# A change to a kernel

A Trainium2 kernel in raw Bass. Each change is traced through the code before it is run; then its result is given, and at the end why.

## The inputs

From the reference program:

~~~python
kernel_name = 'mk_flamingo_gated_d2_seqx_r8_a7bb2d'
~~~

The reference program's inputs, by name, type and shape:

~~~text
x: float32 [64, 64, 256]
ctx_2048: float32 [64, 64, 256]
g_xattn: float32 [2]
g_ffn: float32 [2]
L0_xattn_q_w: float32 [256, 2048]
L0_xattn_q_b: float32 [2048]
L0_xattn_k_w: float32 [256, 2048]
L0_xattn_k_b: float32 [2048]
L0_xattn_v_w: float32 [256, 2048]
L0_xattn_v_b: float32 [2048]
L0_xattn_ki_w: float32 [256, 2048]
L0_xattn_ki_b: float32 [2048]
L0_xattn_vi_w: float32 [256, 2048]
L0_xattn_vi_b: float32 [2048]
L0_xattn_o_w: float32 [2048, 256]
L0_xattn_o_b: float32 [256]
L0_xattn_nq_s: float32 [2048]
L0_xattn_nkt_s: float32 [2048]
L0_xattn_nki_s: float32 [2048]
L0_ffn_W: float32 [256, 256]
L0_ffn_b: float32 [256]
L0_ffn_lora_A: float32 [8, 16, 256]
L0_ffn_lora_B: float32 [8, 256, 16]
L0_ffn_gate_w: float32 [8, 256]
L0_ffn_gate_b: float32 [8]
L1_ffn_A: float32 [8, 64, 256]
L1_ffn_Bw: float32 [8, 256, 64]
L1_ffn_Wg: float32 [8, 256]
~~~

## The kernel

This version passes the check below. Parts that the changes do not touch are left out, as marked.

~~~python
from contextlib import ExitStack
import concourse.bass as bass
from concourse import mybir
F32 = mybir.dt.float32
F32R = mybir.dt.float32r
I32 = mybir.dt.int32
ALU = mybir.AluOpType
ACT = mybir.ActivationFunctionType
AXX = mybir.AxisListType.X
P = 128
BATCH, SEQ, D = 64, 64, 256
H, HD = 16, 128
INNER = H * HD
PAIRS = H // 2
DC = D // P
NT = 4
GT = NT * P
NG = BATCH * SEQ // GT
E0, R0 = 8, 16
E1, R1 = 8, 64
K0 = 2
C0, C1 = E0 * R0, E1 * R1
CT1 = C1 // P
B_NT = 2 * NT
M0 = C0 + E0 + D
# ... lines 26 to 32 left out
        self.sem, self.per = sem, per
# ... lines 34 to 38 left out
class Chain:
    def __init__(self, eng, sem):
        self.eng, self.sem, self.base, self.n = eng, sem, 0, 0
# ... lines 42 to 48 left out
    def link(self, ins):
        self.mark(ins)
        self.wait()
def rsqrt_guess(dve, chain, y, t, v):
    chain.link(dve.tensor_scalar(t.bitcast(I32), v.bitcast(I32), 1, None, ALU.logical_shift_right))
    chain.link(dve.tensor_scalar(y.bitcast(I32), t.bitcast(I32), -1.0, float(RSQRT_SEED), ALU.mult, ALU.add))
def rsqrt_newton(dve, chain, y, t, v, steps):
    for _ in range(steps):
        chain.link(dve.tensor_tensor(t, y, y, ALU.mult))
        chain.link(dve.scalar_tensor_tensor(out=t, in0=t, scalar=-0.5, in1=v, op0=ALU.mult, op1=ALU.mult))
        chain.link(dve.scalar_tensor_tensor(out=y, in0=t, scalar=1.5, in1=y, op0=ALU.add, op1=ALU.mult))
def moments(dve, chain, moment, var_eps, stats):
# ... lines 61 to 63 left out
    chain.link(dve.tensor_scalar(var_eps, moment[:, :, 1], LN_EPS, None, ALU.add))
def is_body(b, n):
    return isinstance(b, int) and b == n
def identity(pool, sem, ident):
    pool.memset(ident, 0.0).then_inc(sem, 1)
    pool.wait_ge(sem, 1)
    pool.affine_select(out=ident, in_=ident, compare_op=ALU.not_equal, fill=1.0, base=0,
                       pattern=[[-1, P]], channel_multiplier=1).then_inc(sem, 1)
IDENT_READY = 2
BSQ_READY = 2
PREP_USES = 2 + 2 * 10
TURN_BANKS = 4
TURN_LAG, ATT_LAG, OUT_LAG = 2, 3, 4
POINTS = "abcde"
LOWS = 4
def three(pe, out, lhs, rhs, start, stop, **kw):
    for n, (a, b) in enumerate(((0, 0), (0, 1), (1, 0))):
        last = pe.matmul(out, lhs[a], rhs[b], start=start and n == 0, stop=stop and n == 2, **kw)
    return last
def layers(nc, stack, x, ctx, g_xattn, g_ffn, q_w, q_b, ki_w, ki_b, vi_w, vi_b, o_w, o_b, nq_s, nki_s,
           lora_w, b0, lora_a, lora_b, gate_w, gate_b, exp_a, exp_b, wg1, out, v_dram, o_dram, c_dram):
    x_t = x.rearrange("b s d -> (b s) d").rearrange("(g t p) d -> g p t d", g=NG, p=P)
    c_t = ctx.rearrange("b s d -> (b s) d").rearrange("(g t p) d -> g p t d", g=NG, p=P)
    c_pairs = ctx.rearrange("(g q t b) s d -> t q g b s d", g=NG, q=2, t=2)
    out_t = out.rearrange("b s d -> (b s) d").rearrange("(g t p) d -> g p t d", g=NG, p=P)
    def sb(name, shape, dt=F32):
        return stack.enter_context(nc.sbuf_tensor(name, shape, dt))
    def both(name, shape):
        return sb(name + "_hi", shape, F32R), sb(name + "_lo", shape, F32R)
    def sem(name):
        return stack.enter_context(nc.semaphore(name))
# ... lines 95 to 101 stand in the diff
    bias0 = sb("bias0", [P, D])
    gbias = sb("gbias", [P, E0])
    prefer = sb("prefer", [P, NT, E0])
    vecs = sb("vecs", [P, 5 * H])
    qscale = sb("qscale", [P, H])
    qbias = sb("qbias", [P, H])
    bsq = sb("bsq", [P, 2, H])
    beta = sb("beta", [P, 2])
    gram = sb("gram", [P, 2, DC, D + 1])
    w_hi = {n: sb(f"{n}_hi", [P, DC, INNER], F32R) for n in "qk"}
    w_lo = {n: sb(f"{n}_lo", [P, DC, INNER], F32R) for n in "qk"}
    sv = sb("sv", [P, 2, 2, DC, 2 * HD], F32R)
    so = sb("so", [P, 2, 2, 2, D], F32R)
    xin = sb("xin", [P, NT, D])
    cin = sb("cin", [P, NT, D])
    xs = sb("xs", [P, DC, GT])
    cs = sb("cs", [P, DC, GT])
    xres = sb("xres", [P, NT, D])
    stats = sb("stats", [P, NT, 6])
# ... lines 121 to 126 left out
    sums_b = sb("sums_b", [P, 2 * NT])
    rqk = sb("rqk", [P, 2 * NT])
    nqk_t = sb("nqk_t", [P, 2 * NT])
    least = sb("least", [P, NT])
    rsum = sb("rsum", [P, NT])
    rinv = sb("rinv", [P, NT])
    with ExitStack() as early:
        raw = [early.enter_context(nc.sbuf_tensor(f"raw{i}", [P, INNER], F32)) for i in range(4)]
    xt_hi, xt_lo = both("xt", [P, DC, GT])
    ct_hi, ct_lo = both("ct", [P, DC, GT])
    v_sb = sb("v_sb", [P, 2, NT, 2 * HD])
    k_sb = sb("k_sb", [P, 2, GT])
    q_sb = sb("q_sb", [P, GT])
    logit = sb("logit", [P, NT, SEQ])
    expo = sb("expo", [P, NT, SEQ])
    prob = sb("prob", [P, NT, SEQ])
    rr = sb("rr", [P, 2, NT, SEQ])
    pt = sb("pt", [P, 2, 2, P])
# ... lines 145 to 151 stand in the diff
    m0t = both("m0t", [P, DC, M0])
    b0t = both("b0t", [P, D])
    a1t = both("a1t", [P, DC, C1])
    g1t = both("g1t", [P, DC, E1])
    b1t = both("b1t", [P, CT1, D])
    with ExitStack() as early:
        vraw = early.enter_context(nc.sbuf_tensor("vraw", [P, DC, INNER], F32))
    with ExitStack() as early:
        raw_w0 = early.enter_context(nc.sbuf_tensor("raw_w0", [P, DC, D], F32))
        raw_a0 = early.enter_context(nc.sbuf_tensor("raw_a0", [P, D], F32))
        raw_b0 = early.enter_context(nc.sbuf_tensor("raw_b0", [P, 2, E0, R0], F32))
        raw_a1 = early.enter_context(nc.sbuf_tensor("raw_a1", [P, CT1, D], F32))
        raw_b1 = early.enter_context(nc.sbuf_tensor("raw_b1", [P, 2, E1, R1], F32))
        raw_g = early.enter_context(nc.sbuf_tensor("raw_g", [E0, 2, D], F32))
    x2 = sb("x2", [P, NT, D])
    with ExitStack() as early:
        xn = early.enter_context(nc.sbuf_tensor("xn", [P, NT, D], F32))
    hm = sb("hm", [P, 2, C1])
    x2t = both("x2t", [P, DC, GT])
    with ExitStack() as early:
        oraw = early.enter_context(nc.sbuf_tensor("oraw", [P, H, D], F32))
    cin2 = sb("cin2", [P, NT, D])
    ct = sb("ctf", [P, DC, GT])
    with ExitStack() as early:
        xa = early.enter_context(nc.sbuf_tensor("xa", [P, NT, C0 + E0], F32))
        xg = early.enter_context(nc.sbuf_tensor("xg", [P, NT, C0], F32))
        xgt = (early.enter_context(nc.sbuf_tensor("xgt_hi", [P, GT], F32R)),
               early.enter_context(nc.sbuf_tensor("xgt_lo", [P, GT], F32R)))
    with ExitStack() as early:
        hmt = (early.enter_context(nc.sbuf_tensor("hmt_hi", [P, 2, CT1, P], F32R)),
               early.enter_context(nc.sbuf_tensor("hmt_lo", [P, 2, CT1, P], F32R)))
# ... lines 183 to 185 left out
    var_eps2 = sb("var_eps2", [P, NT])
    ntmp2 = sb("ntmp2", [P, NT])
    rstd2 = sb("rstd2", [P, NT])
    shift2 = sb("shift2", [P, NT])
    lg0 = sb("lg0", [P, NT, E0])
    work = sb("work", [P, NT, E0])
    pick = [sb(f"pick{i}", [P, NT, E0]) for i in range(2)]
    top = sb("top", [P, 2, NT])
    best = sb("best", [P, NT])
    gexp = sb("gexp", [P, NT])
    gw = sb("gw", [P, 2, NT])
    gates = sb("gates", [P, NT, E0])
    csum = sb("csum", [P, NT])
    lg1 = sb("lg1", [P, NT, E1])
    ex1 = sb("ex1", [P, NT, E1])
    coef = sb("coef", [P, NT, E1])
    gt = sb("gt", [E1, GT])
    banks = [stack.enter_context(nc.psum_tensor(f"bank{i}", [P, 512], F32)) for i in range(8)]
# ... lines 204 to 209 stand in the diff
    s_obias = sem("s_obias")
    s_tanh = sem("s_tanh")
    s_raw = [sem(f"s_raw{i}") for i in range(4)]
    s_first = sem("s_first")
    s_whi = sem("s_whi")
    s_wlo = sem("s_wlo")
    s_prep = sem("s_prep")
    s_prepev = sem("s_prepev")
    s_ptzero = sem("s_ptzero")
    s_chain = sem("s_chain")
    s_vraw = sem("s_vraw")
    s_oraw = sem("s_oraw")
    s_vhi = sem("s_vhi")
    s_vlo = sem("s_vlo")
    s_ohi = sem("s_ohi")
    s_olo = sem("s_olo")
    s_vkept = [sem(f"s_vkept{i}") for i in range(2)]
    s_okept = [sem(f"s_okept{i}") for i in range(2)]
# ... lines 228 to 244 left out
    rk_full = signal("rk_full", 1)
# ... lines 246 to 327 left out
    for (name, i, _, read), bank in FIRST:
        HOME[name, i, 0] = banks[bank], newest[bank]
        newest[bank] = read, 0, i
    for b in range(NG):
        for name, i, part, read in SIDE:
            if part in parts_of(b):
                bank = 6 + count % 2
                HOME[name, i, b + GROUP[part]] = banks[bank], newest[bank]
                newest[bank], count = (read, b + GROUP[part], i), count + 1
# ... lines 337 to 348 left out
    for g, uses, where in END:
        for (name, i, _, read), bank in zip(uses, where):
            HOME[name, i, g] = banks[bank], newest[bank]
# ... lines 352 to 368 left out
    late_uses = [
        ([(raw_w0[:, o, c * P:(c + 1) * P], P, c * D + o * P) for c in range(DC) for o in range(2)],
         [(c * D, D, [t[:, c, C0 + E0:M0] for t in m0t]) for c in range(DC)]),
        ([(raw_a0[:, c * P:(c + 1) * P], P, c * C0) for c in range(DC)]
         + [(raw_g[:, w, c * P:(c + 1) * P], E0, DC * C0 + (w * DC + c) * E0) for w in range(2) for c in range(DC)],
         [(c * C0, C0, [t[:, c, 0:C0] for t in m0t]) for c in range(DC)]
         + [(DC * C0 + c * E0, E0, [t[:, c, C0:C0 + E0] for t in m0t]) for c in range(DC)]
         + [(DC * C0 + DC * E0, DC * E1, [t[:, :, :].rearrange("p c e -> p (c e)") for t in g1t])]),
# ... lines 377 to 380 left out
        *[([(raw_b1[:, o, 2 * k:2 * k + 2, :].rearrange("p e r -> p (e r)"), P, (k - k0) * D + o * P)
            for k in (k0, k0 + 1) for o in range(2)],
           [(0, 2 * D, [t[:, k0:k0 + 2, :].rearrange("p k d -> p (k d)") for t in b1t])])
# ... lines 384 to 388 left out
    AFF_AT = {(11, "b"): 0, (11, "d"): 1, (12, "b"): 2, (12, "d"): 3}
    ATT_AT = {(13, "b"): 0, (13, "d"): 1}
    CHOICE_AT = {"xn3": (14, "d"), ("xt3", 0): (H, "b"), ("xt3", 1): (H, "d"), "gt": (H + 1, "b"),
                 "lg": (H + 1, "d"), "choice": (H + 1, "e"), "ex1": (H + 2, "a"), "scale": (H + 2, "a")}
    LAST_CHOICE_AT = {"xn3": (14, "d"), ("xt3", 0): (15, "b"), ("xt3", 1): (15, "c"), "gt": (15, "e")}
    def choice_at(b, h, p, name):
        if "S" in parts_of(b) and (LAST_CHOICE_AT if b == LAST else CHOICE_AT).get(name) == (h, p):
            return [b - 1]
        return [b - 2] if "T" in parts_of(b) and CHOICE_AT.get(name) == (h + H, p) else []
    LATE_AT = {(14, "c"): 0, (14, "d"): 1, (14, "e"): 2, (15, "a"): 3, (15, "b"): 4, (15, "c"): 5, (15, "d"): 6}
    def v_half(buf, p, part):
        return buf[:, p % 2, part, :, :]
    def by_batch(v):
        return v.rearrange("p (q t b n) -> p q b t n", q=2, t=2, b=2)
    def keys(t, b):
        at = (t // 2 * 4 + b * 2 + t % 2) * SEQ
        return slice(at, at + SEQ)
    def attention_bank(g, h):
# ... lines 407 to 412 stand in the diff
        return pt[t * SEQ:(t + 1) * SEQ, :, :, t * SEQ:(t + 1) * SEQ]
    block = stack.enter_context(nc.Block())
    @block.sync
    def _(sp):
        def view(t, g):
            return t[g] if isinstance(g, int) else t[bass.ds(g, 1)].rearrange("g p t d -> p (g t) d")
        def load_inputs(g):
            gr_read.wait(sp, g - 1, 2 * NT - 1)
            sp.dma_start(xin[:, :, :], view(x_t, g)).then_inc(xin_in.sem, 16)
            for t in range(2):
                for q in range(2):
                    part = c_pairs[t, q]
                    part = part[g:g + 1] if isinstance(g, int) else part[bass.ds(g, 1)]
                    sp.dma_start(cin[t * SEQ:(t + 1) * SEQ, 2 * q:2 * q + 2, :],
                                 part.rearrange("g b s d -> s (g b) d")).then_inc(cin_in.sem, 16)
        def pair(buf, p):
            return buf[:, p % 2].rearrange("p a b n -> p (a b n)").bitcast(F32)
        def keep_values(p):
# ... lines 431 to 440 left out
        def fetch_outputs(b, p):
            sp.wait_ge(o_full.sem, o_full.count(b, 2 * p - 3))
            if is_body(b, 1):
                sp.wait_ge(s_okept[p % 2], 16 * PAIRS // 2)
            sp.dma_start(pair(so, p), o_dram[p]).then_inc(so_in[p % 2].sem, 16)
        def load_late():
# ... lines 447 to 457 left out
            for n, v in enumerate((gate_w, wg1)):
# ... lines 459 to 465 left out
        def load_context(g):
            if is_body(g, 0):
# ... lines 468 to 484 left out
        def body(b):
            for h in range(1, H, 2):
# ... lines 487 to 489 left out
                elif not is_body(b, NG - 1):
                    fetch_values(b, (h + 3 - H) // 2, h)
                if h == 7 and not is_body(b, 1):
                    store(b - 2)
                if h == 9 and not is_body(b, NG - 1):
# ... lines 495 to 502 left out
        for j, v in enumerate((q_b, nq_s, nki_s, ki_b, vi_b)):
# ... lines 504 to 525 left out
                    keep_context(1)
                if h == 13:
                    load_inputs(2)
            elif h:
                if h // 2 + 1 < PAIRS:
                    keep_values(h // 2 + 1)
                if h == H - 4:
                    load_late()
            if h >= H - 3 and h % 2:
                fetch_values(0, (h + 3 - H) // 2, h)
        load_context(0)
        body(1)
        for b in range(2, NG - 1):
            body(b)
        body(NG - 1)
        store(NEXT)
        store_half(LAST, 0)
        store_half(LAST, 1)
        out_sent.wait(sp, LAST, 31)
# ... lines 545 to 553 stand in the diff
            pool.wait_ge(xres_in.sem, xres_in.count(b, 15))
            for t in range(NT):
                last = pool.tensor_tensor(xres[:, t, :], xres[:, t, :], obias[:, :], ALU.add)
            last.then_inc(xres_ready.sem, 1)
        def with_mixture_bias(s):
            pool.wait_ge(xn1_ready.sem, xn1_ready.count(s, 0))
            if s == LAST:
                pool.wait_ge(xn_half[0], 1)
            for t in range(NT):
                last = pool.tensor_tensor(xres[:, t, :], xres[:, t, :], bias0[:, :], ALU.add)
            last.then_inc(x1b_ready.sem, 1)
        def with_context_sum(s):
            pool.wait_ge(xn2_ready.sem, xn2_ready.count(s, 0))
            if s == LAST:
                pool.wait_ge(xn_half[1], 1)
            pool.wait_ge(csum_ready.sem, csum_ready.count(s, 0))
            for t in range(NT):
                x = tokens(s)[:, t, :]
                last = pool.tensor_tensor(x, x, csum[:, t:t + 1].to_broadcast([P, D]), ALU.add)
            last.then_inc(x2c_ready.sem, 1)
        def body(b):
            with_mixture_bias(b - 1)
            with_context_sum(b - 1)
            if not is_body(b, NG):
# ... lines 578 to 585 left out
    def _(act):
# ... lines 587 to 662 left out
        def mixture_rows(s, t):
            act.wait_ge(xa_full.sem, xa_full.count(s, t))
            act.activation(xa[:, t, :], bank_of("xa", t, s)[:, 0:C0 + E0], ACT.Copy).then_inc(xa_ready.sem, 1)
# ... lines 666 to 668 left out
        def gated_high(s):
            act.wait_ge(xg_full.sem, xg_full.count(s, 0))
            act.activation(xgt[0][:, :], bank_of("xg", 0, s)[:, :], ACT.Copy).then_inc(xgt_hi_ready.sem, 1)
        def affinity(s, j):
            act.wait_ge(aff_full.sem, aff_full.count(s, j))
            act.activation(th[:, j, :, :].rearrange("p c d -> p (c d)"), bank_of("aff", j, s)[:, :], ACT.Tanh,
                           scale=0.5 * float(SEQ) ** -0.5).then_inc(th_ready.sem, 1)
# ... lines 676 to 690 left out
        def choice_share(b, h, p):
            for e in choice_at(b, h, p, "xn3"):
                later_normalise(e, 2, x2, xn3_ready)
            for j in range(2):
                for e in choice_at(b, h, p, ("xt3", j)):
                    turned(e, "xt3", j, xt3_full, x2t[0], xt3_hi_ready)
# ... lines 697 to 700 left out
        def share(b, h, p):
# ... lines 702 to 712 left out
            if "S" in parts:
                if at == (5, "e"):
                    later_normalise(s, 0, xres, xn1_ready)
                if at == (6, "c"):
                    turned(s, "xt1", 0, xt1_full, x2t[0], xt1_hi_ready)
                if at == (6, "d"):
                    turned(s, "xt1", 1, xt1_full, x2t[0], xt1_hi_ready)
# ... lines 720 to 742 left out
        def step(b, h):
# ... lines 744 to 755 left out
            if main:
                project(b, h, 1)
                if h == H - 1 and not is_body(b, NG - 1):
                    split_context(b + 1)
            share(b, h, "d")
            if main:
                project(b, h, 2)
                if h == H - 1 and not is_body(b, NG - 1):
                    split_tokens(b + 1)
            share(b, h, "e")
        def end():
            later_normalise(LAST, 0, xres, xn1_ready, (2, 3))
            for j in range(2):
                turned(LAST, "xt1", j, xt1_full, x2t[0], xt1_hi_ready)
# ... lines 770 to 779 left out
            for j in range(2):
                turned(LAST, "xt3", j, xt3_full, x2t[0], xt3_hi_ready)
# ... lines 782 to 821 left out
    def _(pe):
        def turn_weight(n, c, f):
            i, j = 2 * n + c, TURN_BANKS * c + f
# ... lines 825 to 830 left out
            if i > 0:
                pe.wait_ge(s_prepev, 2 + 10 * n + j - TURN_BANKS + 1 if c else 2 + TURN_BANKS + f + 1)
            b = banks[f]
            for k in range(4):
                h = 4 * f + k
                last = pe.transpose(b[:, k * P:(k + 1) * P], raw[i][:, h * P:(h + 1) * P], ident[:, :])
            last.then_inc(s_prep, 1)
        def gram_matrix(n, f):
            pe.wait_ge(s_prepev, 2 + 10 * n + TURN_BANKS + f + 1)
            for c in range(DC):
                for h in range(4 * f, 4 * f + 4):
                    last = pe.matmul(banks[TURN_BANKS + c][:, c * P:D + 1], wt[:, h, c * P:(c + 1) * P],
# ... lines 843 to 851 left out
        def transposes(b, t):
            g, dst = b + 1, take("tr", t, b + 1)
            if t == 0:
                pe.wait_ge(xn_ready.sem, xn_ready.count(g, 0))
                pe.wait_ge(cin_in.sem, cin_in.count(g, 63))
                split_lo.wait(pe, g - 1, 1)
            for n, src in enumerate((xin, cin)):
                for c in range(DC):
                    last = pe.transpose(dst[:, (2 * n + c) * P:(2 * n + c + 1) * P], src[:, t, c * P:(c + 1) * P],
                                        ident[:, :])
            last.then_inc(tr_full.sem, 1)
        def gram_products(b, t):
            g = b + 1
            pe.wait_ge(tr_read.sem, tr_read.count(g, t))
            for n, src in enumerate((xs, cs)):
                dst = take("gr", 2 * t + n, g)
                for c in range(DC):
                    last = pe.matmul(dst[:, c * P:D + 1], src[:, c, t * P:(t + 1) * P],
                                     gram[:, n, c, c * P:D + 1], start=c == 0, stop=c == DC - 1)
            last.then_inc(gr_full.sem, 1)
# ... lines 872 to 879 stand in the diff
                pj_read.wait(pe, g, 3 * H - 2)
            else:
                ao_ready.wait(pe, g, h - 2 if (g, h) == (LAST, H - 1) else h - 1)
            bank = attention_bank(g, h)
            for q in range(2):
                last = pe.transpose(bank[:, q * P:(q + 1) * P],
                                    prob[:, 2 * q:2 * q + 2, :].rearrange("p t l -> p (t l)"), ident[:, :])
            last.then_inc(pt_full.sem, 1)
        def attend(g, h):
            for half in pt_ready:
                pe.wait_ge(half.sem, half.count(g, h))
            pe.wait_ge(pj_read.sem, pj_read.count(g, 3 * (h + 1 - h % 2) + 1))
            dst = by_batch(attention_bank(g, h)[:, :])
            for q in range(2):
                for i in range(2):
                    last = pe.matmul(dst[:, q, i], v_sb[:, (h // 2) % 2, 2 * q + i, (h % 2) * HD:(h % 2 + 1) * HD],
                                     pt[:, q, i, :], start=True, stop=True)
            last.then_inc(pv_full.sem, 1)
        def scores(g, h):
# ... lines 899 to 906 left out
        def output(g, h):
            p = (h % H) // 2
            if is_body(g, 1 if h < 0 else 0):
# ... lines 910 to 925 left out
        def values(g, h):
            b, p = bank_for(g, 3 * h + 1), h // 2
            if is_body(g, 0):
# ... lines 929 to 948 left out
        def turned(s, name, j, src, full):
            dst = take(name, j, s)
            for t in range(2):
                for c in range(DC):
                    last = pe.transpose(dst[:, (t * DC + c) * P:(t * DC + c + 1) * P],
                                        src[:, 2 * j + t, c * P:(c + 1) * P], ident[:, :])
            last.then_inc(full.sem, 1)
        def mixture_rows(s, t):
            dst, cols, n = take("xa", t, s), slice(t * P, (t + 1) * P), C0 + E0 if s == LAST else M0
            pe.wait_ge(xt1_ready.sem, xt1_ready.count(s, t // 2))
            for c in range(DC):
                last = three(pe, dst[:, 0:n], [v[:, c, cols] for v in x2t], [v[:, c, 0:n] for v in m0t],
                             start=c == 0, stop=c == DC - 1)
            last.then_inc(xa_full.sem, 1)
        def gated_rows(s):
            dst = take("xg", 0, s)
            pe.wait_ge(xg_ready.sem, xg_ready.count(s, 0))
            for t in range(NT):
                last = pe.transpose(dst[:, t * P:(t + 1) * P], xg[:, t, :], ident[:, :])
            last.then_inc(xg_full.sem, 1)
        def mixture_base(dst, t):
            for c in range(DC):
                three(pe, dst[:, t % 2 * D:(t % 2 + 1) * D], [v[:, c, t * P:(t + 1) * P] for v in x2t],
                      [v[:, c, C0 + E0:M0] for v in m0t], start=c == 0 and t % 2 == 0, stop=False, skip_group_check=True)
        def mixture_lora(s, dst, t):
            return three(pe, dst[:, t % 2 * D:(t % 2 + 1) * D], [v[:, t * P:(t + 1) * P] for v in xgt],
# ... lines 975 to 1006 left out
        def turned_gates(s):
            dst = take("gt", 0, s)
            pe.wait_ge(xt3_ready.sem, xt3_ready.count(s, 1))
            for c in range(DC):
                last = three(pe, dst[0:E1, :], [v[:, c, :] for v in g1t], [v[:, c, :] for v in x2t],
                             start=c == 0, stop=c == DC - 1)
            last.then_inc(gt_full.sem, 1)
        def gate_logits(s):
            dst = take("lg", 0, s)
            pe.wait_ge(gt_ready.sem, gt_ready.count(s, 0))
            for t in range(NT):
                last = pe.transpose(dst[:, t * E1:(t + 1) * E1], gt[:, t * P:(t + 1) * P], ident[0:E1, 0:E1])
            last.then_inc(lg_full.sem, 1)
        def expert_rows(s, t):
            dst, cols = take("h", t, s), slice(t * P, (t + 1) * P)
            for c in range(DC):
                last = three(pe, dst[:, :], [v[:, c, cols] for v in x2t], [v[:, c, :] for v in a1t],
                             start=c == 0, stop=c == DC - 1)
            last.then_inc(h_full.sem, 1)
        def expert_turned(s, t):
            dst, rows = take("hm", t, s), chosen(s, t)
            pe.wait_ge(hm_ready.sem, hm_ready.count(s, t))
            for k in range(CT1):
                last = pe.transpose(dst[:, k * P:(k + 1) * P], rows[:, k * P:(k + 1) * P], ident[:, :])
            last.then_inc(hm_full.sem, 1)
        def expert_out(s, j, tiles=(0, 1)):
            dst = take("y", j, s)
            for t in tiles:
                pe.wait_ge(hmt_ready.sem, hmt_ready.count(s, 2 * j + t))
                for k in range(CT1):
                    last = three(pe, dst[:, t * D:(t + 1) * D], [v[:, k, :] for v in turned_rows(s, 2 * j + t)],
                                 [v[:, k, :] for v in b1t], start=k == 0, stop=k == CT1 - 1)
            if tiles[-1] == 1:
                last.then_inc(y_full.sem, 1)
        def late_turned(u):
# ... lines 1042 to 1044 left out
            for src, rows, at in late_uses[u][0]:
                last = pe.transpose(dst[:, at:at + rows], src, ident[0:rows, 0:rows])
# ... lines 1047 to 1114 left out
            if main and (b, h) != (0, 0):
                project(b, h, 0)
            share(b, h, "b")
            if (b, h) == (0, 1):
                norms(-1)
                gr_read.wait(pe, 0, 2 * NT - 1)
            if live(b, h - 1):
                scores(b, h - 1)
            if live(b, h - TURN_LAG):
                prob_transpose(b, h - TURN_LAG)
            share(b, h, "c")
            if main:
                values(b, h)
            share(b, h, "d")
            if main:
                project(b, h, 2)
            share(b, h, "e")
        def awake(bank, n):
            for _ in range(n):
# ... lines 1134 to 1140 stand in the diff
            pe.wait_ge(scales[0].sem, scales[0].count(LAST, 0))
            awake(take("xt1", 0, LAST), 3)
            pe.wait_ge(xn_half[0], 1)
            turned(LAST, "xt1", 0, xn, xt1_full)
            pe.wait_ge(xn1_ready.sem, xn1_ready.count(LAST, 0))
            turned(LAST, "xt1", 1, xn, xt1_full)
            awake(take("xa", 0, LAST), 4)
            for t in range(NT):
                mixture_rows(LAST, t)
            for t in range(NT):
                expert_turned(NEXT, t)
            dst = [take("lora", j, LAST) for j in range(2)]
            for t in range(NT):
                mixture_base(dst[t // 2], t)
            gated_rows(LAST)
            awake(take("aff", 0, LAST), 5)
            pe.wait_ge(xgt_ready.sem, xgt_ready.count(LAST, 0))
            for t in range(NT):
                last = mixture_lora(LAST, dst[t // 2], t)
# ... lines 1160 to 1177 left out
            turned(LAST, "xt3", 1, xn, xt3_full)
            awake(take("gt", 0, LAST), 4)
            turned_gates(LAST)
            expert_rows(LAST, 0)
            gate_logits(LAST)
            expert_rows(LAST, 1)
            expert_rows(LAST, 2)
            expert_turned(LAST, 0)
            expert_rows(LAST, 3)
            expert_turned(LAST, 1)
            expert_out(LAST, 0, (0,))
            expert_turned(LAST, 2)
            expert_out(LAST, 0, (1,))
            expert_turned(LAST, 3)
            expert_out(LAST, 1)
        pe.wait_ge(s_ident, IDENT_READY)
        pe.wait_ge(s_ones, 1)
        warm(8)
# ... lines 1196 to 1202 stand in the diff
            turn_weight(0, 0, f)
        turn_weight(0, 1, 0)
        for f in range(4):
            if f < 3:
                turn_weight(0, 1, f + 1)
            gram_matrix(0, f)
        transposes(-1, 0)
        transposes(-1, 1)
        for f in range(4):
            turn_weight(1, 0, f)
        transposes(-1, 2)
        transposes(-1, 3)
        turn_weight(1, 1, 0)
        for f in range(4):
            if f < 3:
                turn_weight(1, 1, f + 1)
            gram_matrix(1, f)
        pe.wait_ge(s_wlo, LOWS)
# ... lines 1221 to 1249 left out
    def _(dve):
        chain = Chain(dve, s_chain)
        use = [0]
        def prepared(bank):
            use[0] += 1
            dve.wait_ge(s_prep, use[0])
            return banks[bank]
# ... lines 1257 to 1262 left out
        def low_part(i):
            n, c = "qk"[i // 2], i % 2
            dve.wait_ge(s_whi, i + 1)
            dve.tensor_tensor(w_lo[n][:, c, :], raw[i][:, :], w_hi[n][:, c, :].bitcast(F32),
                              ALU.subtract).then_inc(s_wlo, 1)
        def value_low(p):
            dve.wait_ge(s_vhi, p + 1)
            dve.tensor_tensor(v_half(sv, p, 1), vraw[:, :, 2 * p * HD:2 * (p + 1) * HD],
                              v_half(sv, p, 0).bitcast(F32), ALU.subtract).then_inc(s_vlo, 1)
        def output_low(p):
            dve.wait_ge(s_ohi, p + 1)
            dve.tensor_tensor(v_half(so, p, 1), oraw[:, 2 * p:2 * p + 2, :], v_half(so, p, 0).bitcast(F32),
                              ALU.subtract).then_inc(s_olo, 1)
        def gram_copies(n):
            b = prepared(TURN_BANKS)
            dve.tensor_copy(gram[:, n, 0, 0:P], b[:, 0:P])
            dve.tensor_scalar(gram[:, n, 0, P:D + 1], b[:, P:D + 1], 2.0, None, ALU.mult).then_inc(s_prepev, 1)
            b = prepared(TURN_BANKS + 1)
            dve.tensor_copy(gram[:, n, 1, P:D], b[:, P:D])
            dve.tensor_scalar(gram[:, n, 1, D:D + 1], b[:, D:D + 1], 2.0, None, ALU.mult).then_inc(s_prepev, 1)
# ... lines 1283 to 1290 left out
        def tile_scales():
            rsqrt_newton(dve, chain, rstd[:, :], nt_t[:, :], var_eps[:, :], 3)
            dve.scalar_tensor_tensor(out=shift[:, :], in0=moment[:, :, 0], scalar=-1.0, in1=rstd[:, :],
                                     op0=ALU.mult, op1=ALU.mult).then_inc(scales_ready.sem, 1)
        def gram_sums(g, t):
            dve.wait_ge(gr_full.sem, gr_full.count(g, t))
            if t > 0:
                dve.wait_ge(gr_read.sem, gr_read.count(g, 2 * t - 1))
            for n, src in enumerate((xin, cin)):
                b = bank_of("gr", 2 * t + n, g)
                dve.tensor_tensor_reduce(gram_j[:, n, :], b[:, 0:D], src[:, t, :], 1.0, b[:, D:D + 1], ALU.mult,
                                         ALU.add, sums[:, n * NT + t:n * NT + t + 1]).then_inc(gr_read.sem, 1)
        def square_norms(g):
            dve.wait_ge(gr_read.sem, gr_read.count(g, 2 * NT - 1))
            for n in range(2):
                half = slice(n * NT, (n + 1) * NT)
                chain.mark(dve.tensor_scalar(sums_b[:, half], sums[:, half], beta[:, n:n + 1],
                                             1.0 / INNER, ALU.add, ALU.mult))
            chain.wait()
# ... lines 1310 to 1319 stand in the diff
            b = bank_of("rk", 0, g)
            for t in range(NT):
                for i in range(2):
                    rows = slice(i * SEQ, (i + 1) * SEQ)
                    last = dve.tensor_scalar(rr[rows, g % 2, t, :], b[rows, keys(t, i)],
                                             rqk[rows, t:t + 1], -float(HD) ** -0.5, ALU.mult, ALU.mult)
            last.then_inc(rr_ready.sem, 1)
        def split(g, n):
            lo, hi, src = ((ct_lo, ct_hi, cs), (xt_lo, xt_hi, xs))[n]
            dve.wait_ge(split_hi.sem, split_hi.count(g, n))
            dve.tensor_tensor(lo[:, :, :], src[:, :, :], hi[:, :, :].bitcast(F32),
                              ALU.subtract).then_inc(split_lo.sem, 1)
        def prob_copy(g, h):
            dve.wait_ge(pt_full.sem, pt_full.count(g, h))
            dve.tensor_copy(pt_part(1), turned_probs(g, h, 1)).then_inc(pt_ready[1].sem, 1)
        def attn_lo(g, h):
            v = 4 * H + h % H
            dve.wait_ge(ao_hi_ready.sem, ao_hi_ready.count(g, h))
            hi, lo = attention_parts(g, h)
            dve.scalar_tensor_tensor(out=lo[:, :], in0=attention_bank(g, h)[:, :], scalar=vecs[:, v:v + 1],
                                     in1=hi[:, :].bitcast(F32), op0=ALU.add,
                                     op1=ALU.subtract).then_inc(ao_ready.sem, 1)
        def logits(g, h):
# ... lines 1343 to 1345 left out
            chain.link(dve.tensor_tensor(logit[:, :, :], at_ps[:, 0:NT * SEQ].rearrange("p (t l) -> p t l", t=NT),
                                         rr[:, (g - (h < 0)) % 2, :, :], ALU.mult))
            dve.tensor_reduce(least[:, :], logit[:, :, :], AXX, ALU.min).then_inc(l_ready.sem, 1)
        def probabilities(g, h):
            dve.wait_ge(e_ready.sem, e_ready.count(g, h))
            chain.link(dve.reciprocal(rinv[:, :], rsum[:, :]))
            dve.tensor_tensor(prob[:, :, :], expo[:, :, :], rinv[:, :].unsqueeze(2).to_broadcast([P, NT, SEQ]),
                              ALU.mult).then_inc(p_ready.sem, 1)
        def first_residual(g, i):
# ... lines 1355 to 1358 left out
            dve.scalar_tensor_tensor(out=rows, in0=o_ps[i][:, :], scalar=tg[:, 0:1], in1=rows,
                                     op0=ALU.mult, op1=ALU.add).then_inc(x1_ready.sem, 1)
        def wide(v):
            return v.unsqueeze(2).to_broadcast([P, NT, E0])
# ... lines 1363 to 1369 left out
        def later_scales(s, n):
            rsqrt_newton(dve, chain, rstd2[:, :], ntmp2[:, :], var_eps2[:, :], 3)
            dve.scalar_tensor_tensor(out=shift2[:, :], in0=moment2[:, :, 0], scalar=-1.0, in1=rstd2[:, :],
                                     op0=ALU.mult, op1=ALU.mult).then_inc(scales[n].sem, 1)
        def turned_low(s, name, j, hi_ready, ready):
            dve.wait_ge(hi_ready.sem, hi_ready.count(s, j))
            hi, lo = [feature_major(v, j) for v in x2t]
            dve.tensor_tensor(lo, token_major(bank_of(name, j, s)), hi.bitcast(F32), ALU.subtract).then_inc(ready.sem, 1)
        def mixture_base(s, t):
# ... lines 1379 to 1381 left out
            dve.scalar_tensor_tensor(out=xres[:, t, :], in0=bank_of("xa", t, s)[:, C0 + E0:M0], scalar=tg[:, 2:3],
                                     in1=xres[:, t, :], op0=ALU.mult, op1=ALU.add).then_inc(base_ready.sem, 1)
        def mixture_logits(s):
            dve.wait_ge(xa_ready.sem, xa_ready.count(s, NT - 1))
            chain.link(dve.tensor_tensor(lg0[:, :, :], xa[:, :, C0:C0 + E0],
                                         gbias[:, :].unsqueeze(1).to_broadcast([P, NT, E0]), ALU.add))
        def first_of_largest(values, top, pick):
            chain.link(dve.tensor_reduce(top, values, AXX, ALU.max))
            chain.link(dve.tensor_tensor(work[:, :, :], values, wide(top), ALU.is_ge))
            chain.link(dve.tensor_tensor(work[:, :, :], work[:, :, :], prefer[:, :, :], ALU.mult))
            chain.link(dve.tensor_reduce(best[:, :], work[:, :, :], AXX, ALU.max))
            chain.link(dve.tensor_tensor(pick, work[:, :, :], wide(best[:, :]), ALU.is_equal))
        def mixture_choice(s):
            mixture_logits(s)
            first_of_largest(lg0[:, :, :], top[:, 0, :], pick[0][:, :, :])
            chain.link(dve.scalar_tensor_tensor(out=lg0[:, :, :], in0=pick[0][:, :, :], scalar=-BIG,
                                                in1=lg0[:, :, :], op0=ALU.mult, op1=ALU.add))
            first_of_largest(lg0[:, :, :], top[:, 1, :], pick[1][:, :, :])
            dve.tensor_tensor(best[:, :], top[:, 1, :], top[:, 0, :], ALU.subtract).then_inc(gap_ready.sem, 1)
        def mixture_weights(s):
            dve.wait_ge(gexp_ready.sem, gexp_ready.count(s, 0))
            chain.link(dve.tensor_scalar(gw[:, 1, :], gexp[:, :], 1.0, None, ALU.add))
            chain.link(dve.reciprocal(gw[:, 0, :], gw[:, 1, :]))
            chain.link(dve.tensor_tensor(gw[:, 1, :], gexp[:, :], gw[:, 0, :], ALU.mult))
            for k in range(K0):
                chain.mark(dve.tensor_tensor(pick[k][:, :, :], pick[k][:, :, :], wide(gw[:, k, :]), ALU.mult))
            chain.wait()
            chain.link(dve.tensor_tensor(gates[:, :, :], pick[0][:, :, :], pick[1][:, :, :], ALU.add))
            dve.tensor_tensor(xg[:, :, :].rearrange("p t (e r) -> p t e r", r=R0),
                              xa[:, :, 0:C0].rearrange("p t (e r) -> p t e r", r=R0),
                              gates[:, :, :].unsqueeze(3).to_broadcast([P, NT, E0, R0]),
                              ALU.mult).then_inc(xg_ready.sem, 1)
        def gated_low(s):
            dve.wait_ge(xgt_hi_ready.sem, xgt_hi_ready.count(s, 0))
            dve.tensor_tensor(xgt[1][:, :], bank_of("xg", 0, s)[:, :], xgt[0][:, :].bitcast(F32),
                              ALU.subtract).then_inc(xgt_ready.sem, 1)
        def residual(s, name, j, full, gate, src, ready):
            dve.wait_ge(full.sem, full.count(s, j))
            new, old = [v[:, 2 * j:2 * j + 2, :].rearrange("p t d -> p (t d)") for v in (tokens(s), src)]
            dve.scalar_tensor_tensor(out=new, in0=bank_of(name, j, s)[:, :], scalar=gate, in1=old,
                                     op0=ALU.mult, op1=ALU.add).then_inc(ready.sem, 1)
        def context_sum(s):
            dve.wait_ge(cin2_in.sem, cin2_in.count(s, 15))
            chain.link(dve.tensor_reduce(csum[:, :], cin2[:, :, :], AXX, ALU.add))
            dve.tensor_scalar(csum[:, :], csum[:, :], tgh[:, 0:1], None, ALU.mult).then_inc(csum_ready.sem, 1)
# ... lines 1427 to 1430 left out
        def expert_choice(s):
            dve.wait_ge(lg1_read.sem, lg1_read.count(s, 0))
            first_of_largest(coef[:, :, :], top[:, 0, :], pick[0][:, :, :])
            dve.tensor_tensor(lg1[:, :, :], coef[:, :, :], wide(top[:, 0, :]), ALU.subtract).then_inc(lg1_ready.sem, 1)
        def expert_scale(s):
            dve.wait_ge(ex1_ready.sem, ex1_ready.count(s, 0))
            chain.link(dve.tensor_reduce(best[:, :], ex1[:, :, :], AXX, ALU.add))
            chain.link(dve.reciprocal(gw[:, 0, :], best[:, :]))
            chain.link(dve.scalar_tensor_tensor(out=coef[:, :, :], in0=pick[0][:, :, :], scalar=EXPERT_SCALING,
                                                in1=wide(gw[:, 0, :]), op0=ALU.mult, op1=ALU.mult))
        def chosen_expert(s, t):
            dve.wait_ge(h_full.sem, h_full.count(s, t))
            dve.tensor_tensor(chosen(s, t).rearrange("p (e r) -> p e r", e=E1),
                              bank_of("h", t, s)[:, :].rearrange("p (e r) -> p e r", e=E1),
                              coef[:, t, :].unsqueeze(2).to_broadcast([P, E1, R1]), ALU.mult).then_inc(hm_ready.sem, 1)
        def expert_low(s, t):
            dve.wait_ge(hmt_hi_ready.sem, hmt_hi_ready.count(s, t))
            hi, lo = [v.rearrange("p k n -> p (k n)") for v in turned_rows(s, t)]
            dve.tensor_tensor(lo, bank_of("hm", t, s)[:, :], hi.bitcast(F32), ALU.subtract).then_inc(hmt_ready.sem, 1)
        def late_low(u):
            dve.wait_ge(late_hi.sem, late_hi.count(0, u))
            for at, n, dst in late_uses[u][1]:
                end = dve.tensor_tensor(dst[1], bank_of("late", u, 0)[:, at:at + n], dst[0].bitcast(F32), ALU.subtract)
            end.then_inc(late_lo.sem, 1)
        def normalise_half(n, src):
            dve.wait_ge(scales[n].sem, scales[n].count(LAST, 0))
            for t in range(2):
                last = dve.tensor_scalar(xn[:, t, :], src[:, t, :], rstd2[:, t:t + 1], shift2[:, t:t + 1],
                                         ALU.mult, ALU.add)
# ... lines 1460 to 1470 left out
        def share(b, h, p):
# ... lines 1472 to 1533 left out
                    if ATT_AT[at] == 0:
                        dve.wait_ge(x2c_ready.sem, x2c_ready.count(s, 0))
                    residual(s, "att", ATT_AT[at], att_full, tgh[:, 0:1], x2, x3_ready)
                if at == (13, "e"):
                    dve.wait_ge(x3_ready.sem, x3_ready.count(s, 1))
                    later_stats(x2)
                if at == (14, "a"):
                    later_variances()
                if at == (14, "b"):
                    later_scales(s, 2)
            if "N" in parts:
                if at == (1, "a"):
                    tile_stats(n)
                if at == (2, "a"):
                    tile_variances()
                if at == (6, "a"):
                    tile_scales()
                if at in GRAM_AT:
                    gram_sums(n, GRAM_AT[at])
# ... lines 1553 to 1559 stand in the diff
                if p == "a" and h % 2 == 0 and 2 <= h // 2 + 1 < PAIRS:
                    value_low(h // 2 + 1)
                if p == "c" and h % 2:
                    output_low((h - 1) // 2)
                if at in LATE_AT:
                    late_low(LATE_AT[at])
        def step(b, h):
            if h == 0 and not is_body(b, 0) and live(b, 0):
                split(b, 0)
            if live(b, h - TURN_LAG):
                probabilities(b, h - TURN_LAG)
            if h == 0 and not is_body(b, 0) and live(b, 0):
                split(b, 1)
            share(b, h, "a")
            if live(b, h - ATT_LAG):
                attn_lo(b, h - ATT_LAG)
            if is_body(b, 0) and h == 1:
                score_factors(0)
            if live(b, h - 1):
# ... lines 1579 to 1590 left out
        def end():
# ... lines 1592 to 1612 left out
            dve.wait_ge(x2c_ready.sem, x2c_ready.count(LAST, 0))
            for j in range(2):
                residual(LAST, "att", j, att_full, tgh[:, 0:1], x, x3_ready)
            dve.wait_ge(x3_ready.sem, x3_ready.count(LAST, 1))
            scales_at_once(LAST, 2, x)
            for j in range(2):
                residual(NEXT, "y", j, y_full, tg[:, 3:4], x2, y_ready)
            for j in range(2):
                turned_low(LAST, "xt3", j, xt3_hi_ready, xt3_ready)
            expert_logits(LAST)
            expert_choice(LAST)
            expert_scale(LAST)
            chosen_expert(LAST, 0)
            chosen_expert(LAST, 1)
            expert_low(LAST, 0)
            chosen_expert(LAST, 2)
            expert_low(LAST, 1)
            chosen_expert(LAST, 3)
            expert_low(LAST, 2)
# ... lines 1632 to 1637 stand in the diff
        chain.mark(dve.tensor_tensor(bsq[:, 1, :], vecs[:, 3 * H:4 * H], vecs[:, 3 * H:4 * H], ALU.mult))
        assert chain.n == BSQ_READY
        chain.link(dve.tensor_tensor(qscale[:, :], vecs[:, H:2 * H], vecs[:, 2 * H:3 * H], ALU.mult))
        chain.mark(dve.tensor_tensor(qbias[:, :], vecs[:, 0:H], qscale[:, :], ALU.mult))
        dve.tensor_reduce(beta[:, :], prepared(TURN_BANKS + 1)[:, 0:2 * H].rearrange("p (n h) -> p n h", n=2), AXX,
                          ALU.add).then_inc(s_prepev, 1)
        bias_column(0)
        for f in range(4):
            weight_copy(0, f)
        weight_copy(1, 0)
        weight_copy(1, 1)
        tile_stats(0)
        weight_copy(1, 2)
        tile_variances()
        tile_scales()
        weight_copy(1, 3)
        low_part(0)
        low_part(1)
        gram_copies(0)
        bias_column(1)
        for f in range(4):
            weight_copy(0, f)
        weight_copy(1, 0)
        weight_copy(1, 1)
        low_part(2)
        weight_copy(1, 2)
        low_part(3)
        weight_copy(1, 3)
        split(0, 0)
        split(0, 1)
        gram_copies(1)
        gram_sums(0, 0)
        gram_sums(0, 1)
        value_low(0)
# ... lines 1672 to 1678 stand in the diff
        dve.wait_ge(s_bias, 48)
        dve.tensor_scalar(obias[:, :], obias[:, :], tg[:, 0:1], None, ALU.mult).then_inc(s_obias, 1)
        chain.mark(dve.tensor_scalar(bias0[:, :], bias0[:, :], tg[:, 2:3], None, ALU.mult))
        chain.link(dve.tensor_scalar(tgh[:, :], tg[:, 1:2], 0.5, None, ALU.mult))
        for h in range(H):
            step(0, h)
        for b in range(1, NG):
            for h in range(H):
                step(b, h)
        probabilities(LAST, H - 2)
        logits(LAST, H - 1)
        expert_logits(NEXT)
        expert_choice(NEXT)
        prob_copy(LAST, H - 2)
        attn_lo(LAST, H - 3)
        probabilities(LAST, H - 1)
        attn_lo(LAST, H - 2)
        prob_copy(LAST, H - 1)
# ... lines 1697 to 1727 left out
~~~

## The check

Each version is built for the chip and then run in the instruction-level simulator with its race detector on. The run must end, and the outputs must be finite and agree with the reference within bounds. A version can fail by a data race, a semaphore race, a deadlock, NaN or inf, wrong values, a read of memory that it has not written, or a refusal by the build. The simulator fills memory that was never written with NaN and refuses most reads of bytes that still belong to an earlier tile.

## Change 1, to the kernel above

~~~diff
--- before.py
+++ after.py
@@ -95,7 +95,7 @@
     def signal(name, per):
         return Signal(sem(name), per)
     ident = sb("ident", [P, P])
-    ones = sb("ones", [P, P])
+    ones = sb("ones", [P, P], F32R)
     tg = sb("tg", [P, 4])
     tgh = sb("tgh", [P, 1])
     obias = sb("obias", [P, D])
@@ -145,7 +145,7 @@
     ao_hi, ao_lo = both("ao", [P, GT])
     with ExitStack() as early:
         gram_j = early.enter_context(nc.sbuf_tensor("gram_j", [P, 2, D], F32))
-    diag = sb("diag", [P, NT, P])
+    diag = sb("diag", [P, NT, P], F32R)
     with ExitStack() as early:
         wt = early.enter_context(nc.sbuf_tensor("wt", [P, H, D + 1], F32))
         vrow = early.enter_context(nc.sbuf_tensor("vrow", [5 * H, HD], F32))
@@ -204,6 +204,7 @@
     o_ps, pj_ps, at_ps, pv_ps, side = banks[0:2], banks[2:4], banks[4], banks[5], banks[6:8]
     s_ident = sem("s_ident")
     s_ones = sem("s_ones")
+    s_prefer = sem("s_prefer")
     s_vec = sem("s_vec")
     s_gate = sem("s_gate")
     s_bias = sem("s_bias")
@@ -407,6 +408,10 @@
         return pj_ps[0] if (g, h) == (LAST, H - 2) else pv_ps
     def attention_parts(g, h):
         return [v["k"][:, 0, 0:GT] for v in (w_hi, w_lo)] if (g, h) == (LAST, H - 2) else [ao_hi, ao_lo]
+    def diag_low(g):
+        if is_body(g, 0):
+            return ao_lo[:, :]
+        return xgt[1][:, :]
     def turned_probs(g, h, t):
         return attention_bank(g, h)[t * SEQ:(t + 1) * SEQ, 0:2 * P].rearrange("p (q b n) -> p q b n", q=2, b=2)
     def pt_part(t):
@@ -545,9 +550,8 @@
     @block.gpsimd
     def _(pool):
         identity(pool, s_ident, ident[:, :])
-        pool.memset(ones[:, :], 1.0).then_inc(s_ones, 1)
         for e in range(E0):
-            pool.memset(prefer[:, :, e:e + 1], float(E0 - e)).then_inc(s_ones, 1)
+            pool.memset(prefer[:, :, e:e + 1], float(E0 - e)).then_inc(s_prefer, 1)
         pool.memset(pt[:, :, :], 0.0).then_inc(s_ptzero, 1)
         pool.wait_ge(s_obias, 1)
         def with_output_bias(b):
@@ -872,8 +876,9 @@
         def norms(b):
             dst = take("rk", 0, b + 1)
             pe.wait_ge(diag_ready.sem, diag_ready.count(b + 1, 0))
-            pe.matmul(dst[:, :], ones[:, :], diag[:, :, :].rearrange("p t n -> p (t n)"),
-                      start=True, stop=True).then_inc(rk_full.sem, 1)
+            for n, part in enumerate((diag[:, :, :].rearrange("p t n -> p (t n)"), diag_low(b + 1))):
+                last = pe.matmul(dst[:, :], ones[:, :], part, start=n == 0, stop=n == 1)
+            last.then_inc(rk_full.sem, 1)
         def prob_transpose(g, h):
             pe.wait_ge(p_ready.sem, p_ready.count(g, h))
             if (g, h) == (LAST, H - 2):
@@ -1134,7 +1139,7 @@
                 pe.matmul(bank[:, :], a1t[0][:, 0, 0:P], a1t[0][:, 0, :], start=True, stop=True)
         def warm(n):
             for _ in range(n):
-                pe.matmul(banks[6][:, 0:P], ones[:, :], ident[:, :], start=True, stop=True)
+                pe.matmul(banks[6][:, 0:P], ones[:, :].bitcast(F32), ident[:, :], start=True, stop=True)
         def end():
             for t in range(NT):
                 expert_rows(NEXT, t)
@@ -1196,7 +1201,7 @@
         pe.wait_ge(s_vec, 80)
         pe.transpose(banks[TURN_BANKS][:, 0:5 * H], vrow[:, :], ident[0:5 * H, 0:5 * H]).then_inc(s_prep, 1)
         pe.wait_ge(s_chain, BSQ_READY)
-        pe.matmul(banks[TURN_BANKS + 1][:, 0:2 * H], ones[:, :], bsq[:, :, :].rearrange("p n h -> p (n h)"),
+        pe.matmul(banks[TURN_BANKS + 1][:, 0:2 * H], ones[:, :].bitcast(F32), bsq[:, :, :].rearrange("p n h -> p (n h)"),
                   start=True, stop=True).then_inc(s_prep, 1)
         warm(3)
         for f in range(4):
@@ -1310,10 +1315,15 @@
             chain.link(dve.tensor_scalar(sums_b[:, :], sums_b[:, :], RMS_EPS, None, ALU.add))
             rsqrt_guess(dve, chain, rqk[:, :], nqk_t[:, :], sums_b[:, :])
             rsqrt_newton(dve, chain, rqk[:, :], nqk_t[:, :], sums_b[:, :], 1)
-        def norm_factors():
+        def norm_factors(g):
             rsqrt_newton(dve, chain, rqk[:, :], nqk_t[:, :], sums_b[:, :], 2)
             for t in range(NT):
                 last = dve.tensor_scalar(diag[:, t, :], ident[:, :], rqk[:, NT + t:NT + t + 1], None, ALU.mult)
+            chain.link(last)
+            for t in range(NT):
+                last = dve.scalar_tensor_tensor(out=diag_low(g)[:, t * P:(t + 1) * P], in0=ident[:, :],
+                                                scalar=rqk[:, NT + t:NT + t + 1], in1=diag[:, t, :].bitcast(F32),
+                                                op0=ALU.mult, op1=ALU.subtract)
             last.then_inc(diag_ready.sem, 1)
         def score_factors(g):
             dve.wait_ge(rk_full.sem, rk_full.count(g, 0))
@@ -1553,7 +1563,7 @@
                 if at == (11, "c"):
                     square_norms(n)
                 if at == (12, "a"):
-                    norm_factors()
+                    norm_factors(n)
                 if at == (14, "c"):
                     score_factors(n)
             if "W" in parts:
@@ -1632,6 +1642,8 @@
             residual(LAST, "y", 0, y_full, tg[:, 3:4], x, y_ready)
             expert_low(LAST, 3)
             residual(LAST, "y", 1, y_full, tg[:, 3:4], x, y_ready)
+        dve.wait_ge(s_ident, IDENT_READY)
+        dve.tensor_scalar(ones[:, :], ident[:, :], 0.0, 1.0, ALU.mult, ALU.add).then_inc(s_ones, 1)
         dve.tensor_copy(vecs[:, :], prepared(TURN_BANKS)[:, 0:5 * H]).then_inc(s_prepev, 1)
         dve.wait_ge(s_prepev, 1)
         chain.mark(dve.tensor_tensor(bsq[:, 0, :], vecs[:, 0:H], vecs[:, 0:H], ALU.mult))
@@ -1672,7 +1684,7 @@
         gram_sums(0, 2)
         gram_sums(0, 3)
         square_norms(0)
-        norm_factors()
+        norm_factors(0)
         value_low(1)
         dve.wait_ge(s_ptzero, 1)
         dve.wait_ge(s_tanh, 1)
~~~

### Trace

1. Hunks in order.
- `ones` becomes F32R, `diag` becomes F32R, both the same size.
- `s_prefer` is added.
- `diag_low(g)` returns `ao_lo` for group 0 and `xgt[1]` otherwise.
- Pool loses the `ones` memset; the eight `prefer` memsets increment `s_prefer`.
- `norms` issues two matmuls into the "rk" bank.
- `warm` and the bsq matmul bitcast `ones` to F32.
- `norm_factors(g)` adds a chain link and four `scalar_tensor_tensor` writes to `diag_low(g)`.
- Both callers pass a group.
- DVE makes `ones` from `ident` and increments `s_ones`.

2. Does the new `ones` start up? DVE waits `s_ident` >= `IDENT_READY` (2), which Pool's memset and affine_select reach. It then computes ident*0+1 = 1.0 everywhere and increments `s_ones` to 1. PE waits `pe.wait_ge(s_ident, IDENT_READY)` and `pe.wait_ge(s_ones, 1)` before `warm(8)`. DVE needs nothing from PE before that write, so no cycle exists. `s_ones` now has one printed incrementer, so the wait can only be met by the `ones` write.

3. Who orders `prefer` now? DVE reads it in `first_of_largest`. Pool writes `prefer`, then `pt` with `s_ptzero`, and DVE passes `dve.wait_ge(s_ptzero, 1)` before step(0, 0). The core that serves a partition does its own instructions in order, and the pt memset completes over all eight cores, so this covers `prefer`. No wait on `s_ones` above 1 is printed; the omitted lines cannot be checked for one.

4. Are the operands legal? The norms matmul has `ones` F32R with `diag` F32R, and `ao_lo` or `xgt[1]`, both F32R and [P, 512]. 512 fp32 columns fill one bank. start is true for n=0 only and stop for n=1, one group, so the second product adds. `diag[...].bitcast(F32)` and the [P,1] scalar are SBUF inputs on the same partitions. `bsq` and `ident` stay F32 beside the bitcast `ones`. No objection is left on types.

5. Is the diag to diag_low hand-over ordered on DVE? The Trainium skill warns that DVE read-after-write on the same engine needs a semaphore. The four diag writes are followed by `chain.link(last)`, and the later writes read `diag` after that wait. The final low write increments `diag_ready`, on an engine that is strict FIFO. PE waits `diag_ready.count(b + 1, 0)`. That closes the hand-over.

6. Group 0 uses `ao_lo`. `norm_factors(0)` runs in the prologue, and `norms(-1)` reads at PE step (0, 1). DVE `score_factors(0)` at h == 1 waits `rk_full`. The first `attn_lo(0, 0)` writes `ao_lo` at h = `ATT_LAG` = 3. So the read is finished before the overwrite.

7. Groups of a middle trip use `xgt[1]`. With b = 5, `norm_factors(6)` runs at (12, "a"). The mixture of s = 4 has to finish before affinity, whose stage sits at (11, "b") and later, so its lora reads of `xgt` are past. `score_factors(n)` at (14, "c") waits `rk_full`, before that group's expert stage at H + 2 and later writes `hmt`. Sizes: xa is 4*136*4 = 2176 B, xg 2048, xgt_hi 2048, so xgt_lo lies at 6272..8320 of that area. hmt_lo lies at 4096..8192 and overlaps, but DVE itself writes it after the `rk_full` wait. The steady state therefore holds.

8. What about the first trip, b = 0? There n = 1, `is_body(1, 0)` is false, and `norm_factors(1)` at DVE step 12, "a" writes `xgt[1]`. Which other buffers own those bytes during body 0? The allocations run: `oraw` [P, H, D] inside `with ExitStack() as early`, released at its end; then `cin2`, `ctf`, and the early group xa, xg, xgt. From the base of `oraw`: cin2 is 0..4096, ctf 4096..8192, xa 8192..10368, xg 10368..12416, xgt_hi 12416..14464, xgt_lo 14464..16512. `oraw` is 16*256*4 = 16384 B, so 0..16384. The overlap is 14464..16384: head 14 from column 32 on, and all of head 15.

9. Is `oraw` finished with by (12, "a") of body 0? The W share says `if p == "c" and h % 2: output_low((h - 1) // 2)`. For h = 11 this is pair 5, for h = 13 pair 6, for h = 15 pair 7. `output_low(7)` reads `oraw[:, 14:16, :]` at (15, "c"), three steps after the write to `xgt[1]`. Before this change the mixture's xgt had no writer in body 0, since `S` work belongs to group b - 1, which does not exist at b = 0. The reuse used to be safe; the new write breaks it.

10. What value comes out? The diag low parts are zero off the diagonal and tiny rounding residues on it. `output_low(7)` computes oraw minus `so` high, where high comes from ACT (its lines are left out). `so` has two buffers by p % 2, so pair 7's high part needs pair 5's slot, filled only at h = 11 "c" and then still read by PE or stored. ACT's cast of pair 7 therefore comes late. If it follows step 12, high and low both encode near-zero data and the projection for heads 14 and 15 is lost. If it precedes, low = residue - high, so high + low is again near zero. In both cases the weights are wrong, finite, and they go to `o_dram` for later groups.

11. Would the detector report a race instead? The DVE write and DVE read are on one queue with many chain waits between them. The ACT cast around h = 14 or 15 also waits on DVE's `l_ready` increments, issued after (12, "a"), which would order it. The placement of that cast and the chunking of the `oraw` load are left out, so an unordered ACT read or DMA write stays possible but is not shown.

12. Remaining: `norm_factors(1)` during b = 0 also meets the late weight loads. raw_w0 to raw_g sit in the area of x2, hm and x2t, below `oraw`, so they are untouched. SBUF and PSUM totals do not grow.

13. Weighing: the ones, semaphore, dtype and group 0 places close. The overwrite of heads 14 and 15 of `oraw` in body 0 is certain from the printed order and sizes. The forecast is finite wrong outputs, with a race on the same bytes as the second possibility.

Verdict before the run: it gives wrong values (chance of passing: 7 in 100).

### Result

The version read memory that it had not written, or went out of bounds.

~~~text
RuntimeError: Attempt to read data for sbuf tensor oraw (id: 88) accessed memory that's potentially conflicting with
  - xgt_lo (line 179, 
~~~

## Trying a fix

Steps 8 and 9 found it: the message's reader `oraw` (id 88) and its conflicting owner `xgt_lo` (line 179; the rest is cut) are that overlap in body 0. Group 1 needs other bytes; `b1t[1]` lies below `oraw` and stays idle until `late_low`.

~~~diff
--- before.py
+++ after.py
@@ -412,4 +412,6 @@
         if is_body(g, 0):
             return ao_lo[:, :]
+        if is_body(g, 1):
+            return b1t[1][:, 0:2, :].rearrange("p k d -> p (k d)")
         return xgt[1][:, :]
     def turned_probs(g, h, t):
~~~

`b1t[1]` gives 512 contiguous F32R columns without adding space. `score_factors(1)` waits `rk_full` at (14, "c"), before the `late_low` of the `b1t` uses at (15, "b") and (15, "d"), so PE has finished reading. Later groups keep `xgt[1]`, after `oraw` is done. The remaining risk is a left-out tensor over `xgt_lo` in middle trips, such as `th`, or a fault hidden by the first. Chance of passing: 83 in 100.

The patched version failed with a data race.

~~~text
RaceCondition: Single-core race (core 0)
WRITE(xgt_lo) without proper synchronization with prior op WRITE(th) which is Activation instruction #335, but this WRITE is only synchronized with Activation instructions through #332.
Prior Instruction I-1210 : ACT Activation wait:S[aff_full]>=4 out=[dt.float32@th_set+1536:[[4096, 128], [1, 512]]] in=[dt.float32@bank6_set:[[512, 128], [1, 512]], 0, 0.0625, 0] func=ActivationFunctionType.Tanh  update:S[th_ready]++1
[cut]
~~~

### A second try, on top of the first

The run got past the `oraw` read, so the first patch holds; a second fault that the first one hid now shows. DVE writes `xgt_lo` while ordered only after ACT instruction #332; #335 is the tanh with `aff_full` >= 4, at `th` element 1536. With 512 elements per j that is j = 3 of group 0, at (12, "d") of `AFF_AT`. `norm_factors(2)` writes at (12, "a") of body 1. `th` bytes 6144..8192 meet `xgt_lo`, likely at 6272..8320 from the same base. The line is `return xgt[1][:, :]`: the mixture is past, but the affinity owns the bytes. A repair needs columns idle from (12, "a") to (14, "c"). `x2t[1]` is such a place: its mixture reads are likely over, and xt3 refills it only from step `H`.

~~~diff
--- before.py
+++ after.py
@@ -414,5 +414,5 @@
         if is_body(g, 1):
             return b1t[1][:, 0:2, :].rearrange("p k d -> p (k d)")
-        return xgt[1][:, :]
+        return x2t[1][:, 0, :]
     def turned_probs(g, h, t):
         return attention_bank(g, h)[t * SEQ:(t + 1) * SEQ, 0:2 * P].rearrange("p (q b n) -> p q b n", q=2, b=2)
~~~

`x2t[1][:, 0, :]` is 512 F32R columns, written by DVE alone and apart from `th`. The mixture residual makes DVE wait for PE's reads before the affinity stage, and `score_factors` waits `rk_full` before the xt3 low parts come. No space or semaphore is added. The risk is a left-out attention product that reads `x2t`, or a mixture wait placed later than assumed; both look unlikely beside `ctf` and `cin2`. Chance of passing: 86 in 100.

The patched version passed the check.

The run confirms both moves in the simulator; the patched version was not run on a chip. The patch cures both faults, keeps the two-part product and gives up no overlap that the printed lines show. Where `th` lies against `xgt_lo`, and where the mixture's wait on PE falls, rest on left-out lines, so those parts of the second try are guesses. `(12, "d")` as the tanh's place is one too: ACT's own share is not printed, and the message's row of 4096 elements has room for eight `j` of 512 where `AFF_AT` lists four places. The first try's places for the `b1t` uses, `(15, "b")` and `(15, "d")`, cannot both be right. The two uses come from one comprehension, so they are neighbours in `late_uses`. They come after the two uses printed first, so `LATE_AT` puts them at `(14, "e")` or later, and the order after `(14, "c")` holds all the same.

## Why change 1 failed

Bytes of a released `early` tensor may be lent out only after the last read of what it holds; the check enforces this by refusing most reads of bytes that another tensor's write has taken. Before the change nothing wrote `xgt_lo` in body 0, which is what protected heads 14 and 15. A chip would be harmed too (not run): on the DVE queue the bytes are overwritten at `(12, "a")`, before `output_low(7)` reads them at `(15, "c")`.

The second fault has another rule: when two engines write bytes which two tensors share, waits must order the writes, directly or through other instructions. The message shows that the write in `norm_factors(n)` is ordered after ACT only through #332, not after the tanh #335, and PE still has to use `th` for the attention product around step 13. Before the change the mixture's own order put the `xgt_lo` write ahead of the affinity stage. On a chip (not run) the later of the two writes destroys what the earlier one left, `th` columns or the low parts of `diag`, unless PE has already read it.

The trace in hindsight. Steps 8 and 9 reached the first cause with correct bytes and a late reader that the printed code confirms. Step 10 turned it into the wrong verdict: "In both cases the weights are wrong, finite" follows the numbers to the output. It assumed that the simulator would let the read happen. Step 11 weighed only a race as the alternative, and step 13 repeats both. The check printed above says that the simulator "refuses most reads of bytes that still belong to an earlier tile"; a read of `oraw` after a write under the name `xgt_lo` meets a refusal of that kind before any output is compared.

Step 7's "The steady state therefore holds" is false, as the first try's run shows. The step compared `xgt_lo` with `hmt_lo` and took the end of the mixture as the end of the danger. It never asked which other tensor reuses the released area, and `th`, filled by the affinity stage that the step itself names, does. It also left open whether PE had finished with the previous `hmt_lo` rows. Step 10's timing for the high part of pair 7 was inferred, not printed.

To carry over. When a change borrows a buffer as scratch at a time when its usual owner does not use it, list every tensor that shares its bytes, released `early` ones and those allocated after it alike, and find the last read and the next write of each, in the first bodies and in the steady state. If a read of a released tensor comes later than the new write, with no write under its own name between them, forecast the checker's refusal of that read, which most such reads meet, before wrong values.
